# A change to a kernel

A Trainium2 kernel in raw Bass. Each change is traced through the code before it is run; then its result is given, and at the end why.

## The kernel

This version passes the check below.

~~~python
import concourse.bass as bass
from concourse import mybir
from contextlib import ExitStack
def adaln_rnn_moe_kernel(nc, x, cond, wx, wh, b, norm_scale, wg, bg, w1, b1, w2, b2, out):
    F32 = mybir.dt.float32
    F32R = mybir.dt.float32r
    U32 = mybir.dt.uint32
    ALU = mybir.AluOpType
    ACT = mybir.ActivationFunctionType
    AX = mybir.AxisListType
    N, T, D = x.shape
    E, H, I2 = w1.shape
    P = 128
    W = 512
    K = 4
    LIMIT, EPS = 7.0, 1e-05
    TL = P // N
    NT = N * T // P
    NG = 4
    EG = E // NG
    NP = E // 2
    HI, LO, HI2 = 0, 32, 64
    CHUNKS = [2, 2, 4]
    NC = len(CHUNKS)
    TILE0 = [sum(CHUNKS[:c]) for c in range(NC + 1)]
    EXPERTS = [W // (n * P) for n in CHUNKS]
    UNIT0 = [sum(E // r for r in EXPERTS[:c]) for c in range(NC + 1)]
    NU = UNIT0[NC]
    WARM, WARM_START, WARM_STEP = 512, 9, 2
    LAG = 3
    SUM_DEPTH = 5
    GROUP0 = list(range(CHUNKS[0])) + list(range(CHUNKS[0], NT + 1, 2))
    XW_TILES = W // P
    NQ = NT // 2
    PW = 2 * P
    STEP_SLOTS = 2
    W1_AT = 2
    HEAD = TL * CHUNKS[0]
    STATS = [None] + [(TL * 2 * (q + 1) - 1 - HEAD) // STEP_SLOTS + 1 for q in range(1, NQ)]
    RSTD, ROUTE, GATES, GATES_T = [[None] + [v + k for v in STATS[1:]] for k in (1, 2, 3, 4)]
    ROWS_OUT = [UNIT0[c + 1] + LAG + 3 for c in range(NC - 1)] + [None]
    ctx = ExitStack()
    with ctx:
        def sb(name, shape, dt=F32):
            return ctx.enter_context(nc.sbuf_tensor(name, shape, dt))
        def pb(name):
            return ctx.enter_context(nc.psum_tensor(name, [P, W], F32))
        def sem(name):
            return ctx.enter_context(nc.semaphore(name))
        rows = sb("rows", [N + 2, D])
        wx_sb = sb("wx_sb", [D, H])
        wh_sb = sb("wh_sb", [H, H])
        x_sb = sb("x_sb", [N, T, D])
        b1_sb = sb("b1_sb", [E, I2])
        wg_sb = sb("wg_sb", [H, E])
        bg_sb = sb("bg_sb", [P, E])
        b2_sb = sb("b2_sb", [HI2 + E, H])
        w1_sb = sb("w1_sb", [H, E, I2])
        w2_sb = sb("w2_sb", [P, E, H])
        warm = sb("warm", [P, WARM], mybir.dt.bfloat16)
        ident = sb("ident", [P, P])
        zeros = sb("zeros", [P, P])
        ones = sb("ones", [P, 1])
        neg_half = sb("neg_half", [P, 1])
        euler = sb("euler", [P, 2, K - 1])
        limit_col = sb("limit_col", [P, 1])
        iota_e = sb("iota_e", [P, E])
        pair_id = sb("pair_id", [P, E])
        select = sb("select", [P, E, P], F32R)
        wg_scaled = sb("wg_scaled", [H, E])
        b_col = sb("b_col", [P, 2])
        lim_b1a = sb("lim_b1a", [P, E])
        one_b1b = sb("one_b1b", [P, E])
        b2_hi = sb("b2_hi", [HI2 + E, H], F32R)
        b2_rows = sb("b2_rows", [P, H], F32R)
        w1_hi = sb("w1_hi", [H, E, 2, P], F32R)
        w1_lo = sb("w1_lo", [H, E, 2, P], F32R)
        w2_hi = sb("w2_hi", [P, E, H], F32R)
        w2_lo = sb("w2_lo", [P, E, H], F32R)
        xT = sb("xT", [D, NT * P])
        hT = sb("hT", [H, (T + 1) * N])
        xh = sb("xh", [H, NT * P])
        sq = sb("sq", [H, NT * P])
        xn = sb("xn", [H, NT * P])
        xn_hi = sb("xn_hi", [H, NT * P], F32R)
        xn_lo = sb("xn_lo", [H, NT * P], F32R)
        meansq = sb("meansq", [P, NT])
        rstd = sb("rstd", [P, NT])
        raw = sb("raw", [P, NT, E])
        logits = sb("logits", [P, NT, E])
        top = sb("top", [P, NT, 8])
        top_i = sb("top_i", [P, NT, 8], U32)
        top_f = sb("top_f", [P, NT, K])
        diff = sb("diff", [P, NT, K])
        expo = sb("expo", [P, NT, K])
        den = sb("den", [P, NT])
        inv = sb("inv", [P, NT])
        gate_k = sb("gate_k", [P, NT, K])
        hot = sb("hot", [P, NT, E, K])
        gate_sum = sb("gate_sum", [P, NT, E])
        gates = sb("gates", [P, NT, E])
        gate_parts = sb("gate_parts", [P, NT, P], F32R)
        gT = sb("gT", [P, NT * P], F32R)
        relu_a = sb("relu_a", [P, 2, W])
        swish = sb("swish", [P, 3, W])
        lin = sb("lin", [P, 2, W])
        act = sb("act", [P, 2, W])
        actg = sb("actg", [P, 3, W])
        act_hi = sb("act_hi", [P, SUM_DEPTH, W], F32R)
        act_lo = sb("act_lo", [P, SUM_DEPTH, W], F32R)
        yT = sb("yT", [P, NT * P])
        y_sb = sb("y_sb", [P, NT, D])
        psA = [pb("psA0"), pb("psA1")]
        psB = [pb("psB0"), pb("psB1")]
        psG, psY, psR, psM = pb("psG"), pb("psY"), pb("psR"), pb("psM")
        rows_loaded = sem("rows_loaded")
        x0_loaded = sem("x0_loaded")
        x_loaded = sem("x_loaded")
        wx_loaded = sem("wx_loaded")
        wh_loaded = sem("wh_loaded")
        b1_loaded = sem("b1_loaded")
        wg_loaded = sem("wg_loaded")
        bg_loaded = sem("bg_loaded")
        b2_loaded = sem("b2_loaded")
        w1_loaded = [sem(f"w1_loaded{g}") for g in range(NG)]
        w2_loaded = [sem(f"w2_loaded{g}") for g in range(NG)]
        warm_ready = sem("warm_ready")
        ident_ready = sem("ident_ready")
        consts_ready = sem("consts_ready")
        x_t = sem("x_t")
        xT_ready = sem("xT_ready")
        wg_ready = sem("wg_ready")
        b2_rows_ready = sem("b2_rows_ready")
        select_ready = sem("select_ready")
        w1_ready = sem("w1_ready")
        w1_hi_ready = sem("w1_hi_ready")
        w2_hi_ready = sem("w2_hi_ready")
        w2_ready = sem("w2_ready")
        m_mm = sem("m_mm")
        m_read = sem("m_read")
        step_mm = sem("step_mm")
        step_done = sem("step_done")
        sq_ready = sem("sq_ready")
        xh_ready = sem("xh_ready")
        rstd_ready = sem("rstd_ready")
        xn_ready = sem("xn_ready")
        top_ready = sem("top_ready")
        index_ready = sem("index_ready")
        hot_ready = sem("hot_ready")
        parts_ready = sem("parts_ready")
        gT_ready = sem("gT_ready")
        a_mm = sem("a_mm")
        b_mm = sem("b_mm")
        g_mm = sem("g_mm")
        y_mm = sem("y_mm")
        relu_done = sem("relu_done")
        swish_done = sem("swish_done")
        lin_done = sem("lin_done")
        act_done = sem("act_done")
        actg_done = sem("actg_done")
        hi_done = sem("hi_done")
        lo_done = sem("lo_done")
        last_lo_done = sem("last_lo_done")
        yT_ready = sem("yT_ready")
        stored = sem("stored")
        dve_chain = sem("dve_chain")
        pool_chain = sem("pool_chain")
        block = ctx.enter_context(nc.Block())
        out_v = out.rearrange("n (j s) d -> s n j d", s=TL)
        w1_v = w1.rearrange("e h i -> h e i")
        w2_v = w2.rearrange("e i h -> i e h")
        def cols(c):
            return slice(TILE0[c] * P, TILE0[c + 1] * P)
        def hcols(c):
            return slice(N + TILE0[c] * P, N + TILE0[c + 1] * P)
        def tiles(c):
            return slice(TILE0[c], TILE0[c + 1])
        def group_tiles(g):
            return range(GROUP0[g], GROUP0[g + 1])
        def group_cols(g, at=0):
            return slice(at + GROUP0[g] * P, at + GROUP0[g + 1] * P)
        def last_group(c):
            return GROUP0.index(TILE0[c + 1]) - 1
        def pair_tiles(q):
            return range(2 * q, 2 * q + 2)
        def pair_group(q):
            return GROUP0.index(2 * q + 2) - 1
        def first_pair(c):
            return TILE0[c] // 2
        def unit(u):
            c = max(k for k in range(NC) if UNIT0[k] <= u)
            return c, (u - UNIT0[c]) * EXPERTS[c], EXPERTS[c]
        def part(c, k):
            return slice(k * CHUNKS[c] * P, (k + 1) * CHUNKS[c] * P)
        def width(u):
            c, e0, r = unit(u)
            return r * CHUNKS[c] * P
        def steps_at(u, slot):
            t = HEAD + STEP_SLOTS * u + slot
            return [t] if slot < STEP_SLOTS and t < T else []
        def step_psum(t):
            k = t % (TL * XW_TILES)
            return psR[:, k * N:(k + 1) * N]
        def at(table, v):
            return [k for k, w in enumerate(table) if w is not None and w == v]
        def psM_turn(what):
            order = ["rows", "b1"] + [(k, g) for g in range(last_group(0) + 1) for k in ("stats", "rstd")]
            order.append(("gates", 0))
            later = []
            for q in range(1, NQ):
                g = pair_group(q)
                later += [(STATS[q], 1, ("stats", g)), (RSTD[q], 1, ("rstd", g)), (GATES_T[q], 3, ("gates", q))]
            later += [(ROWS_OUT[c], 4, ("out", c)) for c in range(NC - 1)]
            order += [k[2] for k in sorted(later, key=lambda k: k[:2])] + [("out", NC - 1)]
            return order.index(what) + 1
        @block.sync
        def _(sp):
            sp.dma_start(rows[0:N, :], cond).then_inc(rows_loaded, 16)
            sp.dma_start(x_sb[:, 0:TL, :], x[:, 0:TL, :]).then_inc(x0_loaded, 16)
            sp.dma_start(rows[N:N + 1, :], b.rearrange("(a n) -> a n", a=1)).then_inc(rows_loaded, 16)
            sp.dma_start(rows[N + 1:N + 2, :], norm_scale.rearrange("(a n) -> a n", a=1)).then_inc(rows_loaded, 16)
            sp.dma_start(x_sb[:, TL:T, :], x[:, TL:T, :]).then_inc(x_loaded, 16)
            sp.dma_start(wg_sb[:, :], wg).then_inc(wg_loaded, 16)
            for g in range(NG):
                ge = slice(g * EG, (g + 1) * EG)
                sp.dma_start(w1_sb[:, ge, :], w1_v[:, ge, :]).then_inc(w1_loaded[g], 16)
                if g == 0:
                    sp.dma_start(b1_sb[:, :], b1).then_inc(b1_loaded, 16)
                if g == 1:
                    sp.dma_start(bg_sb[:, :], bg.partition_broadcast(P)).then_inc(bg_loaded, 16)
                sp.dma_start(w2_sb[:, ge, :], w2_v[:, ge, :]).then_inc(w2_loaded[g], 16)
            for r in (HI, LO, HI2):
                sp.dma_start(b2_sb[r:r + E, :], b2).then_inc(b2_loaded, 16)
            for c in range(NC):
                sp.wait_ge(m_read, psM_turn(("out", c)))
                for s in range(TL):
                    sp.dma_start(out_v[s][:, tiles(c), :], y_sb[s * N:(s + 1) * N, tiles(c), :]).then_inc(stored, 16)
            sp.wait_ge(stored, 16 * TL * NC)
        @block.gpsimd
        def _(pool):
            chain = [0]
            def link(ins):
                chain[0] += 1
                ins.then_inc(pool_chain, 1)
                pool.wait_ge(pool_chain, chain[0])
            pool.dma_start(wx_sb[:, :], wx).then_inc(wx_loaded, 16)
            pool.dma_start(wh_sb[:, :], wh).then_inc(wh_loaded, 16)
            link(nc.gpsimd.memset(zeros[:, :], 0.0))
            nc.gpsimd.affine_select(out=ident[:, :], in_=zeros[:, :], compare_op=ALU.not_equal, fill=1.0, base=0,
                                    pattern=[[-1, P]], channel_multiplier=1).then_inc(ident_ready, 1)
            nc.gpsimd.memset(ones[:, :], 1.0)
            nc.gpsimd.memset(neg_half[:, :], -0.5)
            nc.gpsimd.memset(euler[:, :, :], 2.718281828459045)
            nc.gpsimd.memset(limit_col[:, :], LIMIT)
            nc.gpsimd.memset(expo[:, :, 0:1], 1.0)
            nc.gpsimd.iota(iota_e[:, :], pattern=[[1, E]], base=0, channel_multiplier=0,
                           allow_small_or_imprecise_dtypes=True)
            nc.gpsimd.memset(gate_parts[:, :, :].bitcast(F32), 0.0).then_inc(consts_ready, 1)
            pool.wait_ge(consts_ready, 1)
            def power_rstd(g):
                ts = group_tiles(g)
                pool.wait_ge(m_read, psM_turn(("stats", g)))
                nc.gpsimd.tensor_tensor(rstd[:, ts.start:ts.stop], meansq[:, ts.start:ts.stop],
                                        neg_half[:, :].to_broadcast([P, len(ts)]), ALU.pow).then_inc(rstd_ready, 1)
            def one_hot(q):
                ts = pair_tiles(q)
                tq = slice(ts.start, ts.stop)
                pool.wait_ge(top_ready, q + 1)
                link(nc.gpsimd.tensor_tensor(expo[:, tq, 1:K], euler[:, :, :], diff[:, tq, 1:K], ALU.pow))
                pool.wait_ge(index_ready, q + 1)
                for j in ts:
                    last = nc.gpsimd.tensor_tensor(hot[:, j, :, :], hot[:, j, :, :],
                                                   expo[:, j:j + 1, :].to_broadcast([P, E, K]), ALU.mult)
                last.then_inc(hot_ready, 1)
            def w2_low(p):
                pool.wait_ge(w2_hi_ready, p + 1)
                pe_ = slice(2 * p, 2 * p + 2)
                nc.gpsimd.tensor_tensor(w2_lo[:, pe_, :], w2_sb[:, pe_, :], w2_hi[:, pe_, :].bitcast(F32),
                                        ALU.subtract).then_inc(w2_ready, 1)
            def add_residuals(q):
                qc = slice(q * PW, (q + 1) * PW)
                pool.wait_ge(step_done, 2 * TL * (q + 1))
                pool.wait_ge(xT_ready, 3)
                nc.gpsimd.tensor_tensor(xh[:, qc], xT[:, qc], hT[:, N + q * PW:N + (q + 1) * PW],
                                        ALU.add).then_inc(xh_ready, 1)
            power_rstd(0)
            power_rstd(1)
            w2_low(0)
            one_hot(0)
            w2_low(1)
            w2_low(2)
            for v in range(NU + 1):
                if 1 <= v <= NU - 1:
                    u = v - 1
                    pool.wait_ge(hi_done, u + 1)
                    if u >= SUM_DEPTH:
                        pool.wait_ge(y_mm, u - SUM_DEPTH + 1)
                    w = width(u)
                    nc.gpsimd.tensor_tensor(act_lo[:, u % SUM_DEPTH, 0:w], actg[:, u % 3, 0:w],
                                            act_hi[:, u % SUM_DEPTH, 0:w].bitcast(F32),
                                            ALU.subtract).then_inc(lo_done, 1)
                for q in at(STATS, v):
                    power_rstd(pair_group(q))
                if v + 3 < NP:
                    w2_low(v + 3)
                for q in at(ROUTE, v):
                    one_hot(q)
                for q in at(RSTD, v):
                    if q == 1:
                        add_residuals(0)
                    add_residuals(q)
        @block.scalar
        def _(acte):
            acte.wait_ge(ident_ready, 1)
            nc.scalar.activation(act[:, 0, 0:1], zeros[:, 0:1], ACT.Gelu_apprx_sigmoid)
            def tanh(t):
                acte.wait_ge(step_mm, t + 1)
                nc.scalar.activation(hT[:, (t + 1) * N:(t + 2) * N], step_psum(t), ACT.Tanh,
                                     bias=b_col[:, 0:1]).then_inc(step_done, 1)
            def w1_high(k):
                p, a = k // 2, k % 2
                pe_ = slice(2 * p, 2 * p + 2)
                acte.wait_ge(w1_loaded[2 * p // EG], 16)
                nc.scalar.activation(w1_hi[:, pe_, a, :], w1_sb[:, pe_, a::2], ACT.Copy).then_inc(w1_hi_ready, 1)
            def w2_high(p):
                pe_ = slice(2 * p, 2 * p + 2)
                acte.wait_ge(w2_loaded[2 * p // EG], 16)
                nc.scalar.activation(w2_hi[:, pe_, :], w2_sb[:, pe_, :], ACT.Copy).then_inc(w2_hi_ready, 1)
            def square(g):
                acte.wait_ge(step_done, TL * GROUP0[g + 1])
                nc.scalar.activation(sq[:, group_cols(g)], hT[:, group_cols(g, N)], ACT.Square).then_inc(sq_ready, 1)
            def act_high(u):
                acte.wait_ge(actg_done, u + 1)
                if u >= SUM_DEPTH:
                    acte.wait_ge(y_mm, u - SUM_DEPTH + 1)
                w = width(u)
                nc.scalar.activation(act_hi[:, u % SUM_DEPTH, 0:w], actg[:, u % 3, 0:w], ACT.Copy).then_inc(hi_done, 1)
            acte.wait_ge(m_read, psM_turn("rows"))
            for t in range(HEAD):
                tanh(t)
                if t == TL:
                    square(0)
                elif t == HEAD - 1:
                    square(1)
                elif W1_AT <= t:
                    w1_high(t - W1_AT - (t > TL))
            acte.wait_ge(consts_ready, 1)
            for k in range(HEAD - W1_AT - 2, 2 * NP):
                w1_high(k)
                if k >= 2 * NP - 3:
                    w2_high(k - 2 * NP + 3)
            for u in range(NU):
                c, e0, r = unit(u)
                if u == 0:
                    acte.wait_ge(m_read, psM_turn("b1"))
                acte.wait_ge(a_mm, u + 1)
                if u >= 2:
                    acte.wait_ge(swish_done, u - 1)
                for k in range(r):
                    o = part(c, k)
                    last = nc.scalar.activation(relu_a[:, u % 2, o], psA[u % 2][:, o], ACT.Relu, scale=-1.0,
                                                bias=lim_b1a[:, e0 + k:e0 + k + 1])
                last.then_inc(relu_done, 1)
                for t in steps_at(u, 0):
                    tanh(t)
                acte.wait_ge(relu_done, u + 1)
                if u >= 3:
                    acte.wait_ge(act_done, u - 2)
                w = width(u)
                nc.scalar.activation(swish[:, u % 3, 0:w], relu_a[:, u % 2, 0:w], ACT.Gelu_apprx_sigmoid, scale=-1.0,
                                     bias=limit_col[:, :]).then_inc(swish_done, 1)
                for t in steps_at(u, 1):
                    tanh(t)
                for q in at(STATS, u + 1):
                    square(pair_group(q))
                if u >= 1:
                    act_high(u - 1)
                if u + 3 < NP:
                    w2_high(u + 3)
            act_high(NU - 1)
        @block.vector
        def _(dve):
            chain = [0]
            def link(ins):
                chain[0] += 1
                ins.then_inc(dve_chain, 1)
                dve.wait_ge(dve_chain, chain[0])
            def stats(g):
                ts = group_tiles(g)
                n = len(ts)
                dve.wait_ge(m_mm, psM_turn(("stats", g)))
                nc.vector.tensor_copy(raw[:, ts.start:ts.stop, :],
                                      psM[:, 16:16 + n * E].rearrange("p (j e) -> p j e", e=E))
                nc.vector.tensor_scalar(meansq[:, ts.start:ts.stop], psM[:, 0:n], 1.0 / H, EPS, ALU.mult,
                                        ALU.add).then_inc(m_read, 1)
            def normalise(g):
                m = psM_turn(("rstd", g))
                dve.wait_ge(m_mm, m)
                nc.vector.scalar_tensor_tensor(xn[:, group_cols(g)], hT[:, group_cols(g, N)], b_col[:, 1:2],
                                               psM[:, 0:len(group_tiles(g)) * P], ALU.mult, ALU.mult).then_inc(m_read, 1)
                dve.wait_ge(m_read, m)
                link(nc.vector.tensor_copy(xn_hi[:, group_cols(g)], xn[:, group_cols(g)]))
                nc.vector.tensor_tensor(xn_lo[:, group_cols(g)], xn[:, group_cols(g)],
                                        xn_hi[:, group_cols(g)].bitcast(F32), ALU.subtract).then_inc(xn_ready, 1)
            def route(q):
                ts = pair_tiles(q)
                tq = slice(ts.start, ts.stop)
                dve.wait_ge(rstd_ready, pair_group(q) + 1)
                for j in ts:
                    last = nc.vector.scalar_tensor_tensor(logits[:, j, :], raw[:, j, :], rstd[:, j:j + 1], bg_sb[:, :],
                                                          ALU.mult, ALU.add)
                link(last)
                for j in ts:
                    last = nc.vector.max(top[:, j, :], logits[:, j, :])
                link(last)
                nc.vector.tensor_tensor(diff[:, tq, :], top[:, tq, 0:K], top[:, tq, 0:1].to_broadcast([P, 2, K]),
                                        ALU.subtract).then_inc(top_ready, 1)
                for j in ts:
                    last = nc.vector.max_index(top_i[:, j, :], top[:, j, :], logits[:, j, :])
                link(last)
                link(nc.vector.tensor_copy(top_f[:, tq, :], top_i[:, tq, 0:K]))
                for j in ts:
                    last = nc.vector.tensor_tensor(
                        hot[:, j, :, :], iota_e[:, :].rearrange("p (e o) -> p e o", o=1).to_broadcast([P, E, K]),
                        top_f[:, j:j + 1, :].to_broadcast([P, E, K]), ALU.is_equal)
                last.then_inc(index_ready, 1)
            def make_gates(q):
                ts = pair_tiles(q)
                tq = slice(ts.start, ts.stop)
                dve.wait_ge(hot_ready, q + 1)
                nc.vector.tensor_reduce(gate_sum[:, tq, :], hot[:, tq, :, :], AX.X, ALU.add)
                link(nc.vector.tensor_reduce(den[:, tq], expo[:, tq, :], AX.X, ALU.add))
                link(nc.vector.reciprocal(inv[:, tq], den[:, tq]))
                link(nc.vector.tensor_tensor(
                    gates[:, tq, :], gate_sum[:, tq, :],
                    inv[:, tq].rearrange("p (j o) -> p j o", o=1).to_broadcast([P, 2, E]), ALU.mult))
                link(nc.vector.tensor_copy(
                    gate_parts[:, tq, :].rearrange("p j (a e) -> p j a e", a=P // HI2)[:, :, :, 0:E],
                    gates[:, tq, :].rearrange("p j (o e) -> p j o e", o=1).to_broadcast([P, 2, P // HI2, E])))
                nc.vector.tensor_tensor(gate_parts[:, tq, LO:LO + E], gates[:, tq, :],
                                        gate_parts[:, tq, HI:HI + E].bitcast(F32),
                                        ALU.subtract).then_inc(parts_ready, 1)
            def copy_gates(q):
                m = psM_turn(("gates", q))
                dve.wait_ge(m_mm, m)
                nc.vector.tensor_copy(gT[:, q * PW:(q + 1) * PW], psM[:, 0:PW]).then_inc(m_read, 1)
            def w1_low(p):
                pe_ = slice(2 * p, 2 * p + 2)
                for a in range(2):
                    dve.wait_ge(w1_hi_ready, 2 * p + a + 1)
                    last = nc.vector.tensor_tensor(w1_lo[:, pe_, a, :], w1_sb[:, pe_, a::2],
                                                   w1_hi[:, pe_, a, :].bitcast(F32), ALU.subtract)
                last.then_inc(w1_ready, 1)
            def round_b2():
                dve.wait_ge(b2_loaded, 48)
                for r in (HI, LO, HI2):
                    last = nc.vector.tensor_copy(b2_hi[r:r + E, :], b2_sb[r:r + E, :])
                link(last)
                nc.vector.tensor_copy(b2_rows[HI:HI + E, :], b2_sb[HI:HI + E, :])
                nc.vector.tensor_copy(b2_rows[LO:LO + E, :], b2_sb[LO:LO + E, :])
                nc.vector.tensor_tensor(b2_rows[HI2:HI2 + E, :], b2_sb[HI2:HI2 + E, :],
                                        b2_hi[HI2:HI2 + E, :].bitcast(F32), ALU.subtract).then_inc(b2_rows_ready, 1)
            def add_h(c):
                dve.wait_ge(y_mm, UNIT0[c + 1])
                dve.wait_ge(xh_ready, first_pair(c + 1))
                nc.vector.tensor_tensor(yT[:, cols(c)], xh[:, cols(c)], psY[:, 0:CHUNKS[c] * P],
                                        ALU.add).then_inc(yT_ready, 1)
            def copy_rows(c):
                m = psM_turn(("out", c))
                dve.wait_ge(m_mm, m)
                nc.vector.tensor_copy(y_sb[:, tiles(c), :], psM[:, 0:CHUNKS[c] * P]
                                      .rearrange("p (j d) -> p j d", d=D)).then_inc(m_read, 1)
            nc.vector.memset(warm[:, :], 0.0).then_inc(warm_ready, 1)
            nc.vector.memset(b2_rows[:, :].bitcast(F32), 0.0)
            dve.wait_ge(m_mm, psM_turn("rows"))
            nc.vector.tensor_copy(hT[:, 0:N], psM[:, 0:N])
            nc.vector.tensor_copy(b_col[:, :], psM[:, N:N + 2]).then_inc(m_read, 1)
            dve.wait_ge(x_t, 1)
            nc.vector.tensor_copy(xT[:, 0:P], psB[0][:, 0:P]).then_inc(xT_ready, 1)
            dve.wait_ge(m_read, psM_turn("rows"))
            dve.wait_ge(wg_loaded, 16)
            nc.vector.tensor_scalar(wg_scaled[:, :], wg_sb[:, :], b_col[:, 1:2], None, ALU.mult).then_inc(wg_ready, 1)
            dve.wait_ge(ident_ready, 1)
            link(nc.vector.tensor_tensor(pair_id[:, :], ident[:, HI:HI + E], ident[:, LO:LO + E], ALU.add))
            nc.vector.tensor_copy(select[:, :, :], pair_id[:, :].rearrange("p (e o) -> p e o", o=1)
                                  .to_broadcast([P, E, P])).then_inc(select_ready, 1)
            dve.wait_ge(m_mm, psM_turn("b1"))
            nc.vector.tensor_scalar(lim_b1a[:, :], psM[:, 0:E], -1.0, LIMIT, ALU.mult, ALU.add)
            nc.vector.tensor_scalar(one_b1b[:, :], psM[:, E:2 * E], 1.0, None, ALU.add).then_inc(m_read, 1)
            dve.wait_ge(x_t, 2)
            nc.vector.tensor_copy(xT[:, P:4 * P], psB[1][:, 0:3 * P]).then_inc(xT_ready, 1)
            w1_low(0)
            stats(0)
            normalise(0)
            dve.wait_ge(x_t, 3)
            nc.vector.tensor_copy(xT[:, 4 * P:NT * P], psG[:, 0:(NT - 4) * P]).then_inc(xT_ready, 1)
            w1_low(1)
            stats(1)
            dve.wait_ge(consts_ready, 1)
            dve.wait_ge(bg_loaded, 16)
            normalise(1)
            route(0)
            round_b2()
            w1_low(2)
            make_gates(0)
            w1_low(3)
            copy_gates(0)
            for v in range(NU + 1):
                for c in range(NC - 1):
                    if v == UNIT0[c + 1] + LAG:
                        add_h(c)
                for q in at(GATES_T, v - 1):
                    copy_gates(q)
                for c in at(ROWS_OUT, v - 1):
                    copy_rows(c)
                if v < NU:
                    c, e0, r = unit(v)
                    dve.wait_ge(b_mm, v + 1)
                    for k in range(r):
                        o = part(c, k)
                        last = nc.vector.tensor_scalar(lin[:, v % 2, o], psB[v % 2][:, o],
                                                       one_b1b[:, e0 + k:e0 + k + 1], LIMIT + 1.0, ALU.add, ALU.min)
                    last.then_inc(lin_done, 1)
                for q in at(STATS, v):
                    stats(pair_group(q))
                if 1 <= v <= NU:
                    u = v - 1
                    dve.wait_ge(g_mm, u + 1)
                    dve.wait_ge(act_done, u + 1)
                    if u >= 3:
                        dve.wait_ge(lo_done, u - 2)
                    w = width(u)
                    nc.vector.tensor_tensor(actg[:, u % 3, 0:w], act[:, u % 2, 0:w], psG[:, 0:w],
                                            ALU.mult).then_inc(actg_done, 1)
                if v < NU:
                    dve.wait_ge(lin_done, v + 1)
                    dve.wait_ge(swish_done, v + 1)
                    w = width(v)
                    nc.vector.scalar_tensor_tensor(act[:, v % 2, 0:w], lin[:, v % 2, 0:w], 1.0 - LIMIT,
                                                   swish[:, v % 3, 0:w], ALU.max, ALU.mult).then_inc(act_done, 1)
                for q in at(RSTD, v):
                    normalise(pair_group(q))
                if v + 4 < NP:
                    w1_low(v + 4)
                for q in at(ROUTE, v):
                    route(q)
                for q in at(GATES, v):
                    make_gates(q)
                if v == NU:
                    u = v - 1
                    dve.wait_ge(hi_done, u + 1)
                    nc.vector.tensor_tensor(act_lo[:, u % SUM_DEPTH, :], actg[:, u % 3, :],
                                            act_hi[:, u % SUM_DEPTH, :].bitcast(F32),
                                            ALU.subtract).then_inc(last_lo_done, 1)
            add_h(NC - 1)
            copy_rows(NC - 1)
        @block.tensor
        def _(pe):
            def turn(what):
                if psM_turn(what) > 1:
                    pe.wait_ge(m_read, psM_turn(what) - 1)
            def transpose_x(j, bank, k):
                for s in range(TL):
                    o = k * P + s * N
                    last = nc.tensor.transpose(bank[:, o:o + N], x_sb[:, j * TL + s, :], ident[0:N, 0:N])
                return last
            def x_wx(j, n):
                pe.wait_ge(xT_ready, 1 if j == 0 else 2 if j < XW_TILES else 3)
                k = j % XW_TILES
                nc.tensor.matmul(psR[:, k * P:(k + n) * P], wx_sb[:, :], xT[:, j * P:(j + n) * P], start=True,
                                 stop=True, skip_group_check=True)
            def step(t):
                if t:
                    pe.wait_ge(step_done, t)
                if t == TL:
                    x_wx(1, XW_TILES - 1)
                elif t == XW_TILES * TL:
                    x_wx(XW_TILES, NT - XW_TILES)
                nc.tensor.matmul(step_psum(t), wh_sb[:, :], hT[:, t * N:(t + 1) * N], start=False, stop=True,
                                 skip_group_check=True).then_inc(step_mm, 1)
            def stats(g):
                ts = group_tiles(g)
                pe.wait_ge(sq_ready, g + 1)
                turn(("stats", g))
                for k, j in enumerate(ts):
                    nc.tensor.matmul(psM[:, k:k + 1], sq[:, j * P:(j + 1) * P], ones[:, :], start=True, stop=True)
                for k, j in enumerate(ts):
                    last = nc.tensor.matmul(psM[:, 16 + k * E:16 + (k + 1) * E], hT[:, N + j * P:N + (j + 1) * P],
                                            wg_scaled[:, :], start=True, stop=True)
                last.then_inc(m_mm, 1)
            def lay_rstd(g):
                pe.wait_ge(rstd_ready, g + 1)
                turn(("rstd", g))
                for k, j in enumerate(group_tiles(g)):
                    last = nc.tensor.transpose(psM[:, k * P:(k + 1) * P], rstd[:, j:j + 1].to_broadcast([P, P]),
                                               ident[:, :])
                last.then_inc(m_mm, 1)
            def keep_warm(n):
                for _ in range(n):
                    nc.tensor.matmul(psA[1][:, 0:WARM], warm[:, 0:P], warm[:, 0:WARM], start=True, stop=True)
            def transpose_gates(q):
                pe.wait_ge(parts_ready, q + 1)
                turn(("gates", q))
                for k, j in enumerate(pair_tiles(q)):
                    last = nc.tensor.transpose(psM[:, k * P:(k + 1) * P], gate_parts[:, j, :].bitcast(F32),
                                               ident[:, :])
                last.then_inc(m_mm, 1)
            def up(u, a, bank, done):
                c, e0, r = unit(u)
                for k in range(r):
                    o = bank[:, part(c, k)]
                    for m, (w, x_part) in enumerate(((w1_hi, xn_hi), (w1_lo, xn_hi), (w1_hi, xn_lo))):
                        last = nc.tensor.matmul(o, w[:, e0 + k, a, :], x_part[:, cols(c)], start=(m == 0), stop=(m == 2))
                last.then_inc(done, 1)
            def lay_gates(u):
                c, e0, r = unit(u)
                n = CHUNKS[c] * P
                if u == UNIT0[c]:
                    pe.wait_ge(m_read, psM_turn(("gates", first_pair(c + 1) - 1)))
                if u >= 1:
                    pe.wait_ge(actg_done, u)
                for k in range(r):
                    last = nc.tensor.matmul(psG[:, k * n:(k + 1) * n], select[:, e0 + k, :], gT[:, cols(c)],
                                            start=True, stop=True)
                last.then_inc(g_mm, 1)
            def down(u):
                c, e0, r = unit(u)
                n = CHUNKS[c] * P
                if u == UNIT0[c]:
                    if c:
                        pe.wait_ge(yT_ready, c)
                    nc.tensor.matmul(psY[:, 0:n], b2_rows[:, :], gT[:, cols(c)], start=True, stop=False)
                if u < NU - 1:
                    pe.wait_ge(lo_done, u + 1)
                else:
                    pe.wait_ge(last_lo_done, 1)
                if c == 0:
                    pe.wait_ge(w2_ready, (e0 + r - 1) // 2 + 1)
                for k in range(r):
                    for m, (w, act_part) in enumerate(((w2_hi, act_hi), (w2_lo, act_hi), (w2_hi, act_lo))):
                        last = nc.tensor.matmul(psY[:, 0:n], w[:, e0 + k, :], act_part[:, u % SUM_DEPTH, part(c, k)],
                                                start=False, stop=(e0 + k == E - 1 and m == 2))
                last.then_inc(y_mm, 1)
            def transpose_out(c):
                pe.wait_ge(yT_ready, c + 1)
                turn(("out", c))
                for k in range(CHUNKS[c]):
                    j = TILE0[c] + k
                    last = nc.tensor.transpose(psM[:, k * P:(k + 1) * P], yT[:, j * P:(j + 1) * P], ident[:, :])
                last.then_inc(m_mm, 1)
            pe.wait_ge(warm_ready, 1)
            keep_warm(WARM_START)
            pe.wait_ge(ident_ready, 1)
            pe.wait_ge(rows_loaded, 48)
            nc.tensor.transpose(psM[:, 0:N + 2], rows[:, :], ident[0:N + 2, 0:N + 2]).then_inc(m_mm, 1)
            pe.wait_ge(x0_loaded, 16)
            transpose_x(0, psB[0], 0).then_inc(x_t, 1)
            pe.wait_ge(wx_loaded, 16)
            pe.wait_ge(wh_loaded, 16)
            pe.wait_ge(m_read, psM_turn("rows"))
            x_wx(0, 1)
            for t in range(HEAD):
                step(t)
                if t == 0:
                    pe.wait_ge(x_loaded, 16)
                if t < NT - 1:
                    last = transpose_x(t + 1, psB[1] if t < 3 else psG, t % 3 if t < 3 else t - 3)
                    if t in (2, NT - 2):
                        last.then_inc(x_t, 1)
                if t == 1:
                    pe.wait_ge(b1_loaded, 16)
                    turn("b1")
                    for a in range(2):
                        last = nc.tensor.transpose(psM[:, a * E:(a + 1) * E], b1_sb[:, a::2], ident[0:E, 0:E])
                    last.then_inc(m_mm, 1)
                if t == TL + 1:
                    pe.wait_ge(consts_ready, 1)
                    pe.wait_ge(wg_ready, 1)
                    stats(0)
                if t == HEAD - 1:
                    lay_rstd(0)
            stats(1)
            keep_warm(WARM_STEP)
            lay_rstd(1)
            keep_warm(WARM_STEP)
            for v in range(NU + LAG):
                if v < NU:
                    c, e0, r = unit(v)
                    if c == 0:
                        pe.wait_ge(w1_ready, (e0 + r - 1) // 2 + 1)
                    if v == UNIT0[c]:
                        pe.wait_ge(xn_ready, last_group(c) + 1)
                    if v >= 2:
                        pe.wait_ge(relu_done, v - 1)
                    up(v, 0, psA[v % 2], a_mm)
                    for t in steps_at(v, 0):
                        step(t)
                    for q in at(STATS, v):
                        stats(pair_group(q))
                    if v >= 2:
                        pe.wait_ge(lin_done, v - 1)
                    up(v, 1, psB[v % 2], b_mm)
                    for q in at(RSTD, v):
                        lay_rstd(pair_group(q))
                if v == 0:
                    transpose_gates(0)
                    pe.wait_ge(b2_rows_ready, 1)
                    pe.wait_ge(select_ready, 1)
                if 1 <= v <= NU:
                    lay_gates(v - 1)
                for t in steps_at(v, 1):
                    step(t)
                if v >= LAG:
                    down(v - LAG)
                for q in at(GATES_T, v):
                    transpose_gates(q)
                for c in at(ROWS_OUT, v):
                    transpose_out(c)
            transpose_out(NC - 1)
_INS = ["x", "cond_1024", "L0_cond_Wx", "L0_cond_Wh", "L0_cond_b", "L0_ffn_norm_scale", "L0_ffn_wg", "L0_ffn_bg",
        "L0_ffn_w1", "L0_ffn_b1", "L0_ffn_w2", "L0_ffn_b2"]
def kernel(**inputs):
    import numpy as _np
    import concourse.bacc as _bacc
    from concourse import mybir as _mybir
    from concourse.bass_utils import run_bass_kernel_spmd as _run
    nc = _bacc.Bacc("TRN2", target_bir_lowering=False, num_devices=1)
    arrays, args = {}, []
    for name in _INS:
        a = _np.ascontiguousarray(inputs[name])
        arrays[f"in_{name}"] = a
        args.append(nc.dram_tensor(f"in_{name}", a.shape, _mybir.dt.from_np(a.dtype), kind="ExternalInput").ap())
    out = nc.dram_tensor("out", inputs["x"].shape, _mybir.dt.float32, kind="ExternalOutput").ap()
    adaln_rnn_moe_kernel(nc, *args, out)
    r = _run(nc, [arrays], core_ids=[0])
    return r.results[0]["out"]
~~~

## The check

Each version is built for the chip and then run in the instruction-level simulator with its race detector on. The run must end, and the outputs must be finite and agree with the reference within bounds. A version can fail by a data race, a semaphore race, a deadlock, NaN or inf, wrong values, a read of memory that it has not written, or a refusal by the build. The simulator fills memory that was never written with NaN and refuses most reads of bytes that still belong to an earlier tile.

## Change 1, to the kernel above

~~~diff
--- before.py
+++ after.py
@@ -37,7 +37,7 @@
     W1_AT = 2
     HEAD = TL * CHUNKS[0]
     STATS = [None] + [(TL * 2 * (q + 1) - 1 - HEAD) // STEP_SLOTS + 1 for q in range(1, NQ)]
-    RSTD, ROUTE, GATES, GATES_T = [[None] + [v + k for v in STATS[1:]] for k in (1, 2, 3, 4)]
+    ROUTE, RSTD, GATES, GATES_T = [[None] + [v + k for v in STATS[1:]] for k in (1, 2, 3, 4)]
     ROWS_OUT = [UNIT0[c + 1] + LAG + 3 for c in range(NC - 1)] + [None]
     ctx = ExitStack()
     with ctx:
@@ -143,6 +143,7 @@
         sq_ready = sem("sq_ready")
         xh_ready = sem("xh_ready")
         rstd_ready = sem("rstd_ready")
+        xn_hi_ready = sem("xn_hi_ready")
         xn_ready = sem("xn_ready")
         top_ready = sem("top_ready")
         index_ready = sem("index_ready")
@@ -162,6 +163,8 @@
         lo_done = sem("lo_done")
         last_lo_done = sem("last_lo_done")
         yT_ready = sem("yT_ready")
+        out_mm = sem("out_mm")
+        rows_ready = sem("rows_ready")
         stored = sem("stored")
         dve_chain = sem("dve_chain")
         pool_chain = sem("pool_chain")
@@ -195,10 +198,14 @@
         def width(u):
             c, e0, r = unit(u)
             return r * CHUNKS[c] * P
+        def gate_bank(u):
+            return psM if u == NU - 1 else psG
         def steps_at(u, slot):
             t = HEAD + STEP_SLOTS * u + slot
             return [t] if slot < STEP_SLOTS and t < T else []
         def step_psum(t):
+            if t < TL:
+                return psY[:, t * N:(t + 1) * N]
             k = t % (TL * XW_TILES)
             return psR[:, k * N:(k + 1) * N]
         def at(table, v):
@@ -211,7 +218,7 @@
                 g = pair_group(q)
                 later += [(STATS[q], 1, ("stats", g)), (RSTD[q], 1, ("rstd", g)), (GATES_T[q], 3, ("gates", q))]
             later += [(ROWS_OUT[c], 4, ("out", c)) for c in range(NC - 1)]
-            order += [k[2] for k in sorted(later, key=lambda k: k[:2])] + [("out", NC - 1)]
+            order += [k[2] for k in sorted(later, key=lambda k: k[:2])]
             return order.index(what) + 1
         @block.sync
         def _(sp):
@@ -232,7 +239,10 @@
             for r in (HI, LO, HI2):
                 sp.dma_start(b2_sb[r:r + E, :], b2).then_inc(b2_loaded, 16)
             for c in range(NC):
-                sp.wait_ge(m_read, psM_turn(("out", c)))
+                if c < NC - 1:
+                    sp.wait_ge(m_read, psM_turn(("out", c)))
+                else:
+                    sp.wait_ge(rows_ready, 2)
                 for s in range(TL):
                     sp.dma_start(out_v[s][:, tiles(c), :], y_sb[s * N:(s + 1) * N, tiles(c), :]).then_inc(stored, 16)
             sp.wait_ge(stored, 16 * TL * NC)
@@ -272,6 +282,10 @@
                     last = nc.gpsimd.tensor_tensor(hot[:, j, :, :], hot[:, j, :, :],
                                                    expo[:, j:j + 1, :].to_broadcast([P, E, K]), ALU.mult)
                 last.then_inc(hot_ready, 1)
+            def xn_low(g):
+                pool.wait_ge(xn_hi_ready, g - CHUNKS[0] + 1)
+                nc.gpsimd.tensor_tensor(xn_lo[:, group_cols(g)], xn[:, group_cols(g)],
+                                        xn_hi[:, group_cols(g)].bitcast(F32), ALU.subtract).then_inc(xn_ready, 1)
             def w2_low(p):
                 pool.wait_ge(w2_hi_ready, p + 1)
                 pe_ = slice(2 * p, 2 * p + 2)
@@ -306,6 +320,8 @@
                 for q in at(ROUTE, v):
                     one_hot(q)
                 for q in at(RSTD, v):
+                    xn_low(pair_group(q))
+                for q in at(GATES, v):
                     if q == 1:
                         add_residuals(0)
                     add_residuals(q)
@@ -329,6 +345,15 @@
             def square(g):
                 acte.wait_ge(step_done, TL * GROUP0[g + 1])
                 nc.scalar.activation(sq[:, group_cols(g)], hT[:, group_cols(g, N)], ACT.Square).then_inc(sq_ready, 1)
+            def copy_gates(q):
+                m = psM_turn(("gates", q))
+                acte.wait_ge(m_mm, m)
+                nc.scalar.activation(gT[:, q * PW:(q + 1) * PW], psM[:, 0:PW], ACT.Copy).then_inc(m_read, 1)
+            def copy_rows(c):
+                m = psM_turn(("out", c))
+                acte.wait_ge(m_mm, m)
+                nc.scalar.activation(y_sb[:, tiles(c), :].rearrange("p j d -> p (j d)"), psM[:, 0:CHUNKS[c] * P],
+                                     ACT.Copy).then_inc(m_read, 1)
             def act_high(u):
                 acte.wait_ge(actg_done, u + 1)
                 if u >= SUM_DEPTH:
@@ -350,6 +375,10 @@
                 if k >= 2 * NP - 3:
                     w2_high(k - 2 * NP + 3)
             for u in range(NU):
+                for q in at(GATES_T, u - 1):
+                    copy_gates(q)
+                for c in at(ROWS_OUT, u - 1):
+                    copy_rows(c)
                 c, e0, r = unit(u)
                 if u == 0:
                     acte.wait_ge(m_read, psM_turn("b1"))
@@ -357,12 +386,13 @@
                 if u >= 2:
                     acte.wait_ge(swish_done, u - 1)
                 for k in range(r):
+                    if k == 1:
+                        for t in steps_at(u, 0):
+                            tanh(t)
                     o = part(c, k)
                     last = nc.scalar.activation(relu_a[:, u % 2, o], psA[u % 2][:, o], ACT.Relu, scale=-1.0,
                                                 bias=lim_b1a[:, e0 + k:e0 + k + 1])
                 last.then_inc(relu_done, 1)
-                for t in steps_at(u, 0):
-                    tanh(t)
                 acte.wait_ge(relu_done, u + 1)
                 if u >= 3:
                     acte.wait_ge(act_done, u - 2)
@@ -378,6 +408,9 @@
                 if u + 3 < NP:
                     w2_high(u + 3)
             act_high(NU - 1)
+            acte.wait_ge(out_mm, 1)
+            nc.scalar.activation(y_sb[:, NT - 4:NT - 2, :].rearrange("p j d -> p (j d)"), psA[0][:, 0:PW],
+                                 ACT.Copy).then_inc(rows_ready, 1)
         @block.vector
         def _(dve):
             chain = [0]
@@ -399,7 +432,11 @@
                 nc.vector.scalar_tensor_tensor(xn[:, group_cols(g)], hT[:, group_cols(g, N)], b_col[:, 1:2],
                                                psM[:, 0:len(group_tiles(g)) * P], ALU.mult, ALU.mult).then_inc(m_read, 1)
                 dve.wait_ge(m_read, m)
-                link(nc.vector.tensor_copy(xn_hi[:, group_cols(g)], xn[:, group_cols(g)]))
+                hi = nc.vector.tensor_copy(xn_hi[:, group_cols(g)], xn[:, group_cols(g)])
+                if g >= CHUNKS[0]:
+                    hi.then_inc(xn_hi_ready, 1)
+                    return
+                link(hi)
                 nc.vector.tensor_tensor(xn_lo[:, group_cols(g)], xn[:, group_cols(g)],
                                         xn_hi[:, group_cols(g)].bitcast(F32), ALU.subtract).then_inc(xn_ready, 1)
             def route(q):
@@ -465,11 +502,6 @@
                 dve.wait_ge(xh_ready, first_pair(c + 1))
                 nc.vector.tensor_tensor(yT[:, cols(c)], xh[:, cols(c)], psY[:, 0:CHUNKS[c] * P],
                                         ALU.add).then_inc(yT_ready, 1)
-            def copy_rows(c):
-                m = psM_turn(("out", c))
-                dve.wait_ge(m_mm, m)
-                nc.vector.tensor_copy(y_sb[:, tiles(c), :], psM[:, 0:CHUNKS[c] * P]
-                                      .rearrange("p (j d) -> p j d", d=D)).then_inc(m_read, 1)
             nc.vector.memset(warm[:, :], 0.0).then_inc(warm_ready, 1)
             nc.vector.memset(b2_rows[:, :].bitcast(F32), 0.0)
             dve.wait_ge(m_mm, psM_turn("rows"))
@@ -480,6 +512,8 @@
             dve.wait_ge(m_read, psM_turn("rows"))
             dve.wait_ge(wg_loaded, 16)
             nc.vector.tensor_scalar(wg_scaled[:, :], wg_sb[:, :], b_col[:, 1:2], None, ALU.mult).then_inc(wg_ready, 1)
+            dve.wait_ge(x_t, 2)
+            nc.vector.tensor_copy(xT[:, P:4 * P], psB[1][:, 0:3 * P]).then_inc(xT_ready, 1)
             dve.wait_ge(ident_ready, 1)
             link(nc.vector.tensor_tensor(pair_id[:, :], ident[:, HI:HI + E], ident[:, LO:LO + E], ALU.add))
             nc.vector.tensor_copy(select[:, :, :], pair_id[:, :].rearrange("p (e o) -> p e o", o=1)
@@ -487,15 +521,13 @@
             dve.wait_ge(m_mm, psM_turn("b1"))
             nc.vector.tensor_scalar(lim_b1a[:, :], psM[:, 0:E], -1.0, LIMIT, ALU.mult, ALU.add)
             nc.vector.tensor_scalar(one_b1b[:, :], psM[:, E:2 * E], 1.0, None, ALU.add).then_inc(m_read, 1)
-            dve.wait_ge(x_t, 2)
-            nc.vector.tensor_copy(xT[:, P:4 * P], psB[1][:, 0:3 * P]).then_inc(xT_ready, 1)
             w1_low(0)
             stats(0)
             normalise(0)
+            stats(1)
+            w1_low(1)
             dve.wait_ge(x_t, 3)
             nc.vector.tensor_copy(xT[:, 4 * P:NT * P], psG[:, 0:(NT - 4) * P]).then_inc(xT_ready, 1)
-            w1_low(1)
-            stats(1)
             dve.wait_ge(consts_ready, 1)
             dve.wait_ge(bg_loaded, 16)
             normalise(1)
@@ -509,10 +541,6 @@
                 for c in range(NC - 1):
                     if v == UNIT0[c + 1] + LAG:
                         add_h(c)
-                for q in at(GATES_T, v - 1):
-                    copy_gates(q)
-                for c in at(ROWS_OUT, v - 1):
-                    copy_rows(c)
                 if v < NU:
                     c, e0, r = unit(v)
                     dve.wait_ge(b_mm, v + 1)
@@ -530,7 +558,8 @@
                     if u >= 3:
                         dve.wait_ge(lo_done, u - 2)
                     w = width(u)
-                    nc.vector.tensor_tensor(actg[:, u % 3, 0:w], act[:, u % 2, 0:w], psG[:, 0:w],
+                    nc.vector.tensor_tensor(actg[:, u % 3, 0:w], act[:, u % 2, 0:w],
+                                            gate_bank(u)[:, 0:w],
                                             ALU.mult).then_inc(actg_done, 1)
                 if v < NU:
                     dve.wait_ge(lin_done, v + 1)
@@ -552,8 +581,14 @@
                     nc.vector.tensor_tensor(act_lo[:, u % SUM_DEPTH, :], actg[:, u % 3, :],
                                             act_hi[:, u % SUM_DEPTH, :].bitcast(F32),
                                             ALU.subtract).then_inc(last_lo_done, 1)
-            add_h(NC - 1)
-            copy_rows(NC - 1)
+            dve.wait_ge(y_mm, NU)
+            dve.wait_ge(xh_ready, NQ)
+            for k in range(2):
+                o = slice((NT - 4 + 2 * k) * P, (NT - 2 + 2 * k) * P)
+                nc.vector.tensor_tensor(yT[:, o], xh[:, o], psY[:, k * PW:(k + 1) * PW], ALU.add).then_inc(yT_ready, 1)
+            dve.wait_ge(out_mm, 2)
+            nc.vector.tensor_copy(y_sb[:, NT - 2:NT, :], psA[1][:, 0:PW].rearrange("p (j d) -> p j d", d=D)
+                                  ).then_inc(rows_ready, 1)
         @block.tensor
         def _(pe):
             def turn(what):
@@ -567,14 +602,13 @@
             def x_wx(j, n):
                 pe.wait_ge(xT_ready, 1 if j == 0 else 2 if j < XW_TILES else 3)
                 k = j % XW_TILES
-                nc.tensor.matmul(psR[:, k * P:(k + n) * P], wx_sb[:, :], xT[:, j * P:(j + n) * P], start=True,
+                bank = psY if j == 0 else psR
+                nc.tensor.matmul(bank[:, k * P:(k + n) * P], wx_sb[:, :], xT[:, j * P:(j + n) * P], start=True,
                                  stop=True, skip_group_check=True)
             def step(t):
                 if t:
                     pe.wait_ge(step_done, t)
-                if t == TL:
-                    x_wx(1, XW_TILES - 1)
-                elif t == XW_TILES * TL:
+                if t == XW_TILES * TL:
                     x_wx(XW_TILES, NT - XW_TILES)
                 nc.tensor.matmul(step_psum(t), wh_sb[:, :], hT[:, t * N:(t + 1) * N], start=False, stop=True,
                                  skip_group_check=True).then_inc(step_mm, 1)
@@ -617,10 +651,12 @@
                 n = CHUNKS[c] * P
                 if u == UNIT0[c]:
                     pe.wait_ge(m_read, psM_turn(("gates", first_pair(c + 1) - 1)))
-                if u >= 1:
+                if u == NU - 1:
+                    pe.wait_ge(m_read, psM_turn(("out", NC - 2)))
+                elif u >= 1:
                     pe.wait_ge(actg_done, u)
                 for k in range(r):
-                    last = nc.tensor.matmul(psG[:, k * n:(k + 1) * n], select[:, e0 + k, :], gT[:, cols(c)],
+                    last = nc.tensor.matmul(gate_bank(u)[:, k * n:(k + 1) * n], select[:, e0 + k, :], gT[:, cols(c)],
                                             start=True, stop=True)
                 last.then_inc(g_mm, 1)
             def down(u):
@@ -663,11 +699,13 @@
                 step(t)
                 if t == 0:
                     pe.wait_ge(x_loaded, 16)
-                if t < NT - 1:
-                    last = transpose_x(t + 1, psB[1] if t < 3 else psG, t % 3 if t < 3 else t - 3)
-                    if t in (2, NT - 2):
-                        last.then_inc(x_t, 1)
-                if t == 1:
+                if t < 3:
+                    last = transpose_x(t + 1, psB[1], t)
+                if t == 2:
+                    last.then_inc(x_t, 1)
+                if t == 3:
+                    x_wx(1, XW_TILES - 1)
+                if t == 4:
                     pe.wait_ge(b1_loaded, 16)
                     turn("b1")
                     for a in range(2):
@@ -680,7 +718,9 @@
                 if t == HEAD - 1:
                     lay_rstd(0)
             stats(1)
-            keep_warm(WARM_STEP)
+            for j in range(4, NT):
+                last = transpose_x(j, psG, j - 4)
+            last.then_inc(x_t, 1)
             lay_rstd(1)
             keep_warm(WARM_STEP)
             for v in range(NU + LAG):
@@ -716,7 +756,12 @@
                     transpose_gates(q)
                 for c in at(ROWS_OUT, v):
                     transpose_out(c)
-            transpose_out(NC - 1)
+            for k in range(2):
+                pe.wait_ge(yT_ready, NC + k)
+                for i in range(2):
+                    j = NT - 4 + 2 * k + i
+                    last = nc.tensor.transpose(psA[k][:, i * P:(i + 1) * P], yT[:, j * P:(j + 1) * P], ident[:, :])
+                last.then_inc(out_mm, 1)
 _INS = ["x", "cond_1024", "L0_cond_Wx", "L0_cond_Wh", "L0_cond_b", "L0_ffn_norm_scale", "L0_ffn_wg", "L0_ffn_bg",
         "L0_ffn_w1", "L0_ffn_b1", "L0_ffn_w2", "L0_ffn_b2"]
 def kernel(**inputs):
~~~

### Trace

1. Hunks in order.
- `ROUTE, RSTD` swap their offsets (1 and 2 after STATS).
- New semaphores: `xn_hi_ready`, `out_mm`, `rows_ready`.
- `gate_bank`: the last unit's gates go to psM instead of psG.
- `step_psum`: steps below TL go to psY.
- `psM_turn`: loses `("out", NC-1)`. sync waits `rows_ready` 2 for the last chunk.
- pool: new `xn_low`; `add_residuals` moves to GATES.
- scalar: gains `copy_gates`, `copy_rows`, a `tanh` between the two Relus, and a tail copy from psA[0].
- vector: `normalise` returns early for g >= 2; copies are removed; preamble order changes; tail splits into halves.
- tensor: `x_wx` uses psY for tile 0, and `x_wx(1, 3)` moves to t == 3. b1 moves to t == 4; x tiles 4..7 are transposed after `stats(1)`; `lay_gates` and the tail change.

2. Sizes. CHUNKS sum to NT = 8, so N*T = 1024. The input shapes are not printed; a consistent assignment is N = 32, T = 32, E = 16, giving TL = 4, HEAD = 8, NP = 8, NU = 32, UNIT0 = [0, 8, 16, 32], EXPERTS = [2, 2, 1]. GROUP0 = [0,1,2,4,6,8]. STATS = 4, 8, 12; ROUTE = 5, 9, 13; RSTD = 6, 10, 14; GATES = 7, 11, 15; GATES_T = 8, 12, 16; ROWS_OUT = 14, 22.

3. psM turns: rows 1, b1 2, stats0 3, rstd0 4, stats1 5, rstd1 6, gates0 7, stats2 8, rstd2 9, stats3 10, gates1 11, rstd3 12, stats4 13, gates2 14, rstd4 15, out0 16, gates3 17, out1 18. PE issue order: v=4 stats2, v=6 rstd2, v=8 stats3 then gates1 at the end, v=10 rstd3, v=12 stats4 then gates2, v=14 rstd4 then out0, v=16 gates3, v=22 out1. The orders agree.

4. Can two engines incrementing `m_read` confuse a wait? Reader k waits `m_mm` >= k, and PE's use k first runs `pe.wait_ge(m_read, psM_turn(what) - 1)`. The increments are thus strictly serial whichever engine makes them, and each value has one possible origin.

5. Head, PE. `x_wx(0,1)` writes psY[:, 0:128] with start=True; steps 0..3 accumulate at psY columns 0, 32, 64, 96. After step 3, `x_wx(1,3)` clears psR's bits and writes 128:512; steps 4..15 use k = 4..15, columns 128..511, so they add onto written data. psR has no earlier reader. At t = 16 `x_wx(4,4)` rewrites all of psR after `step_done` 16. Does down(0) overwrite psY too early? PE has waited for `step_done` well past 4, and the b2 matmul uses start=True, clearing old bits.

6. Does x_wx(1,3) hang? It waits `xT_ready` 2. DVE does rows, x_t 1, `wg_scaled`, then x_t 2, which PE raised after the t = 2 transposes. None of these needs PE's t = 3. b1 then follows at t = 4: turn 2 needs m_read 1, and DVE waits m_mm 2 after its xT copy. stats(0) at t = 5 needs m_read 2 and `sq_ready` 1, from ACT at t = 4.

7. DVE order after that: stats(0), normalise(0) with m_mm 4, stats(1) with m_mm 5, w1_low(1) with `w1_hi_ready` 4 (ACT at t = 5, 6), then x_t 3. PE: lay_rstd(0) at t = 7, stats(1) after m_read 4, four tile transposes into psG (512 columns), x_t 3, lay_rstd(1). stats(1) precedes x_t on both engines, so there is no cycle. psG is next written by lay_gates(0), after m_read 7, which DVE raises behind its psG read.

8. Swap of ROUTE and RSTD. At v = 5 `route(1)` needs `rstd_ready` 3: pool's power_rstd at v = 4, after m_read 8 from DVE v = 4. one_hot(1) at v = 5 needs top and index from DVE v = 5; make_gates(1) at v = 7 needs `hot_ready` 2. rstd2 at v = 6 needs m_read 8.

9. xn_low. g = 2, 3, 4 wait `xn_hi_ready` 1, 2, 3; the increment sits on the hi copy, which follows `wait_ge(m_read, m)` guarding xn. `xn_ready` gets 1, 2 from DVE and 3, 4, 5 from pool at v = 6, 10, 14. PE demands 3 at v = 8 and 5 at v = 16. Pool's third increment follows DVE's first two, since the hi copy is later on DVE behind waits. All operands are SBUF, legal for GpSimd. The unlinked hi copy has no DVE reader.

10. Residuals at v = 7 cover q = 0 and 1, then v = 11 and 15. add_h(0) at v = 11 needs 1, add_h(1) at v = 19 needs 2, and the tail needs 4. `step_done` 32 is reached in unit 11, before v = 15.

11. ACT copies. copy_gates(1) at u = 9 waits m_mm 11, from the end of PE v = 8. PE there needs m_read 10 (DVE v = 8 stats, before its g_mm wait). lay_gates(8) in v = 9 waits m_read 11 and ACT's u = 9 copy precedes its relu. At u = 13, turn 14 follows DVE v = 12's read 13. out0 at u = 15: PE v = 14 needs m_read 15 from normalise(4), which needs g_mm 14, issued earlier in PE v = 14. gates3 at u = 17 needs read 16 from u = 15; lay_gates(16) at v = 17 receives it. out1 is read at u = 23. No cycle. Copy to F32R is the form `act_hi` already takes from ACT, and PSUM is readable by ScalarE.

12. The tanh inside `if k == 1` would vanish for r = 1. Slot-0 steps t = 8 + 2u stop at u = 11, while r = 2 holds through u = 15. All twelve run.

13. Last unit gates. lay_gates(31) at v = 32 drops the actg wait, but writes psM, whose last reader is out1: it waits m_read 18. DVE multiplies from `gate_bank(31)` = psM after g_mm 32. Width is 512 = one bank. The psG read of unit 30 is in another bank, so the Trainium skill's PSUM page rule on two engines in one bank is kept.

14. Tail. DVE waits y_mm 32 and xh 4, adds tiles 4,5 (yT_ready 3) and 6,7 (4). PE writes psA[0] then psA[1], waiting 3 and 4. The last psA readers were relus 30 and 31; yT_ready follows act(31), swish(31) and `relu_done` 32, so both are finished. ACT reads psA[0] after out_mm 1, while DVE reads psA[1] after out_mm 2 and has finished psY by its own increments. Concurrent accesses fall in different banks. `rows_ready` reaches 2 only with both increments, and sync waits 2. y_sb tiles 4..7 are all written.

15. Weighing. Turn order, producers and bank separation all close. The riskiest new access is the last gates into psM, closed by `pe.wait_ge(m_read, psM_turn(("out", NC - 2)))`. The remaining doubt lies in the unprinted shapes. The forecast is a pass.

Verdict before the run: it passes the check (chance of passing: 90 in 100).

### Result

The version passed the check.

## Why change 1 passed

A near version deadlocked:

~~~text
DeadlockException: Deadlock detected!
simulate(): machine quiescent with 37 timeline(s) still parked — deadlock:
  core 0 I-105: parked on SemWait { wait: SyncWait { sync_type: semaphore, id: 130, ant_name: Some("m_read"), wait_mode: sem_ge_imm, wait_value: Some(3), wait_reg: None }, receive_overhead_ns: 35 }
  core 0 I-1266: parked on SemWait { wait: SyncWait { sync_type: semaphore, id: 121, ant_name: Some("xT_ready"), wait_mode: sem_ge_imm, wait_value: Some(2), wait_reg: None }, receive_overhead_ns: 29 }
[cut]
~~~

From that version to this one:

~~~diff
--- before.py
+++ after.py
@@ -513,4 +513,6 @@
             dve.wait_ge(wg_loaded, 16)
             nc.vector.tensor_scalar(wg_scaled[:, :], wg_sb[:, :], b_col[:, 1:2], None, ALU.mult).then_inc(wg_ready, 1)
+            dve.wait_ge(x_t, 2)
+            nc.vector.tensor_copy(xT[:, P:4 * P], psB[1][:, 0:3 * P]).then_inc(xT_ready, 1)
             dve.wait_ge(ident_ready, 1)
             link(nc.vector.tensor_tensor(pair_id[:, :], ident[:, HI:HI + E], ident[:, LO:LO + E], ALU.add))
@@ -520,6 +522,4 @@
             nc.vector.tensor_scalar(lim_b1a[:, :], psM[:, 0:E], -1.0, LIMIT, ALU.mult, ALU.add)
             nc.vector.tensor_scalar(one_b1b[:, :], psM[:, E:2 * E], 1.0, None, ALU.add).then_inc(m_read, 1)
-            dve.wait_ge(x_t, 2)
-            nc.vector.tensor_copy(xT[:, P:4 * P], psB[1][:, 0:3 * P]).then_inc(xT_ready, 1)
             w1_low(0)
             stats(0)
~~~

The easiest break was the new place of `x_wx(1, XW_TILES - 1)`. At t == 3 PE waits `xT_ready` 2, and only at t == 4 does it issue the b1 transposes that raise `m_mm` to 2.

The tensor code therefore requires the vector engine to copy psB[1] before it waits for b1. The line `nc.vector.tensor_copy(xT[:, P:4 * P], psB[1][:, 0:3 * P])` with its `dve.wait_ge(x_t, 2)` now stands before `dve.wait_ge(m_mm, psM_turn("b1"))`. `x_t` reaches 2 from the t == 2 transposes, so nothing in front of the copy needs PE's t == 3.

The near version had the copy after the b1 reads. PE waited for `xT_ready` 2, and the vector engine waited for `m_mm` 2, which PE would raise one step later. In the message, I-1266 on `xT_ready` >= 2 fits only the `x_wx(1, ...)` wait. I-105 on `m_read` >= 3 is likely the Pool wait in `power_rstd(0)`, a bystander. The vector wait on `m_mm` is likely in the cut part.

The original kernel had the late copy too. There the b1 transposes came at t == 1 and `x_wx(1, ...)` at t == TL, so the order was safe. The rule, that in-order queues must not wait on each other's later work, comes from the code and the message.

The trace in hindsight. Step 6 decided it: it put the copy before the b1 wait and found nothing ahead of it that needs PE's t = 3, which is the very cycle the near run shows. Step 2 guessed N = 32, T = 32 and E = 16, as the input shapes are not printed. The turn numbers, the twelve slot-0 steps of step 12 and the wait values of steps 8 to 14 rest on that guess. The recount from it agrees: STATS 4, 8, 12, out1 at turn 18, `yT_ready` 3 and 4 at the tail. The pass settles, for the simulator and the shapes of the check only, the doubt over the psM order shared by the vector and scalar engines; it does not show that the guessed shapes are the real ones. How the chip behaves is not run.

To carry over. When a wait on a copied operand is moved ahead of another transfer on the tensor queue, check that the vector queue makes that copy before it waits for that other transfer.
